# A change to a kernel

A Trainium2 kernel in Tile. Each change is traced through the code before it is run; then its result is given, and at the end why.

## The inputs

From the reference program:

~~~python
kernel_name = 'mk_cond_seq_d4_seqx_r4_36b2bd'
~~~

The reference program's inputs, by name, type and shape:

~~~text
x: float32 [64, 64, 256]
cond_256: float32 [64, 64]
L0_cond_norm_w: float32 [256, 64]
L0_cond_up_w: float32 [2048, 256]
L0_cond_down_w: float32 [256, 1024]
L1_cond_attn_gamma_w: float32 [256, 64]
L1_cond_attn_beta_w: float32 [256, 64]
L1_cond_W_q: float32 [256, 256]
L1_cond_W_k: float32 [256, 256]
L1_cond_W_v: float32 [256, 256]
L1_cond_W_o: float32 [256, 256]
L1_cond_attn_alpha_w: float32 [256, 64]
L1_cond_ffn_gamma_w: float32 [256, 64]
L1_cond_ffn_beta_w: float32 [256, 64]
L1_cond_gate_w: float32 [1024, 256]
L1_cond_hidden_w: float32 [1024, 256]
L1_cond_out_w: float32 [256, 1024]
L1_cond_out_b: float32 [256]
L1_cond_ffn_alpha_w: float32 [256, 64]
L2_cond_weight: float32 [256]
L2_cond_bias: float32 [256]
L2_cond_lin_w: float32 [256, 64]
L2_cond_lin_b: float32 [256]
L3_cond_Wd: float32 [128, 256]
L3_cond_bd: float32 [128]
L3_cond_Wu: float32 [256, 128]
L3_cond_bu: float32 [256]
L3_cond_Wdd: float32 [32768, 64]
L3_cond_bdd: float32 [32768]
L3_cond_Wdu: float32 [32768, 64]
L3_cond_bdu: float32 [32768]
~~~

## The kernel

This version passes the check below.

~~~python
from contextlib import ExitStack
import concourse.bass as bass
import concourse.tile as tile
from concourse import mybir
from concourse.masks import make_identity
from concourse._compat import with_exitstack
F32 = mybir.dt.float32
F32R = mybir.dt.float32r
BF16 = mybir.dt.bfloat16
AF = mybir.ActivationFunctionType
ALU = mybir.AluOpType
AX = mybir.AxisListType
PSUM = bass.MemoryType.PSUM
DRAM = bass.MemoryType.DRAM
P = 128
NB = 64
L = 64
D = 256
NTOK = NB * L
T = 512
NBLK = NTOK // T
BB = T // L
TT = T // P
FF = 1024
BN = 128
SEQ = ("clsxol", "2lms0", "31")
LAG = {0: [], 1: [], 2: [], 3: [0, 1]}
BW = {k: 1 for k in range(-8, 0)}
G, PTS, WL, PL = 2, 3, 3, 6
X1 = 5
MAGIC = 12582912.0
V_NORM, V_AG, V_AB, V_AA, V_FG, V_FB, V_FA, V_LIN = range(8)
@with_exitstack
def tile_kernel(ctx: ExitStack, tc, xT, x, condT, cw, upT, downT, qkvT, woT, ghT, outT_w,
                vecs, rows, g1, g2, gb, out):
    nc = tc.nc
    const = ctx.enter_context(tc.tile_pool(name="const", bufs=1))
    wts = ctx.enter_context(tc.tile_pool(name="wts", bufs=1))
    main = ctx.enter_context(tc.tile_pool(name="main", bufs=1))
    dram = ctx.enter_context(tc.tile_pool(name="dram", bufs=1, space=DRAM))
    x1d = dram.tile([NTOK, D], F32, name="x1d")
    x2d = dram.tile([NTOK, D], F32, name="x2d")
    alphad = dram.tile([3, NB, D], F32, name="alphad")
    s1d = dram.tile([2, NB, 128, BN], F32, name="s1d")
    s2d = dram.tile([2, NB, 64, D], F32, name="s2d")
    pools = {}
    side = ExitStack()
    pools["kv"] = side.enter_context(tc.tile_pool(name="kv", bufs=1, side="right"))
    phase = ExitStack()
    pools["a"] = phase.enter_context(tc.tile_pool(name="a", bufs=1))
    pools["ps"] = phase.enter_context(tc.tile_pool(name="psa", bufs=1, space=PSUM))
    pools["tags"] = dict(mm=8)
    uid = [0]
    def bank(tag):
        uid[0] += 1
        tags = pools["tags"]
        if tag not in tags:
            tag = "mm"
        return pools["ps"].tile([P, 512], F32, tag=tag, bufs=tags[tag], name=f"{tag}_{uid[0]}")
    def block(name):
        return main.tile([P, TT, D], F32, tag="x1", bufs=X1, name=name)
    def tok(ap, i):
        return ap[i * T:(i + 1) * T, :].rearrange("(t p) d -> p t d", p=P)
    def mm3(out, l, r, first, last):
        nc.tensor.matmul(out, lhsT=l[0], rhs=r[0], start=first, stop=False)
        nc.tensor.matmul(out, lhsT=l[0], rhs=r[1], start=False, stop=False)
        nc.tensor.matmul(out, lhsT=l[1], rhs=r[0], start=False, stop=last)
    def b3(ap):
        return ap.rearrange("p (b l) -> p b l", l=L)
    zero = const.tile([P, P], BF16, name="zero")
    nc.vector.memset(zero, 0.0)
    def warm(n):
        if n:
            wb = bank("mm")
            for _ in range(n):
                nc.tensor.matmul(wb, lhsT=zero, rhs=zero.unsqueeze(1).broadcast_to([P, 4, P]), start=True, stop=True)
    ident = const.tile([P, P], F32, name="ident")
    make_identity(nc, ident)
    nhalf = const.tile([P, TT], F32, name="nhalf")
    nc.gpsimd.memset(nhalf, -0.5)
    ct = const.tile([P, NB], F32, name="ct")
    for s in range(2):
        nc.sync.dma_start(out=ct[s * 64:(s + 1) * 64], in_=condT)
    gl = [pools["a"].tile([P, P], F32R, name=f"gl{k}") for k in range(2)]
    gf = main.tile([P, P], F32, tag="xg", bufs=2, name="gf")
    nc.vector.memset(gf, 0.0)
    for s in range(2):
        h = slice(s * 64, (s + 1) * 64)
        nc.vector.tensor_scalar(gf[h, h], ct[h], 0.1, None, ALU.mult)
    nc.scalar.copy(gl[0], gf)
    nc.vector.tensor_tensor(gl[1], gf, gl[0].bitcast(F32), ALU.subtract)
    cv = const.tile([P, 8, 2, NB], F32, name="cv")
    vc = const.tile([P, 7, 2], F32, name="vc")
    w2 = const.tile([P, 2], F32, name="w2")
    par = const.tile([P, 2], F32, name="par")
    def bc(v, c, i):
        return cv[:, v, c, i * BB:(i + 1) * BB].unsqueeze(2).broadcast_to([P, BB, L])
    def cond_vector(cwv):
        pb = bank("mm")
        for c in range(2):
            nc.tensor.matmul(pb[:, c * NB:(c + 1) * NB], lhsT=cwv[:, c * P:(c + 1) * P], rhs=ct[0:64],
                             start=True, stop=True)
        return pb[:, 0:2 * NB].rearrange("p (c b) -> p c b", c=2)
    def cond_norm():
        cwn = main.tile([64, D], F32, tag="st", bufs=2, name="cwn")
        nc.sync.dma_start(out=cwn, in_=cw[:, V_NORM, :])
        nc.vector.tensor_scalar(cv[:, V_NORM], cond_vector(cwn), 1.0, None, ALU.add)
    def cond_rest():
        part = const.tile([P, 1], mybir.dt.int32, name="part")
        nc.gpsimd.iota(part, pattern=[[0, 1]], base=0, channel_multiplier=1)
        pbit = const.tile([P, 1], mybir.dt.int32, name="pbit")
        nc.vector.tensor_scalar(pbit, part, 16, None, ALU.bitwise_and)
        pf = const.tile([P, 1], F32, name="pf")
        nc.vector.tensor_copy(pf, pbit)
        nc.vector.tensor_scalar(par[:, 1:2], pf, 1.0 / 16.0, None, ALU.mult)
        nc.vector.tensor_scalar(par[:, 0:1], pf, -1.0 / 16.0, 1.0, ALU.mult, ALU.add)
        nc.sync.dma_start(out=vc, in_=vecs)
        nc.vector.tensor_tensor(w2, vc[:, 1, :], vc[:, 1, :], ALU.mult)
        bo = main.tile([NB, D], F32, tag="junk", bufs=1, name="bo")
        nc.sync.dma_start(out=bo, in_=rows[0:1, :].broadcast_to([NB, D]))
        al = main.tile([NB, 3, D], F32, tag="xn", bufs=1, name="al")
        for v0 in (1, 5):
            n = min(4, 8 - v0)
            cwt = main.tile([64, 4, D], F32, tag="x1", bufs=X1, name=f"cwt{v0}")
            nc.sync.dma_start(out=cwt[:, :n], in_=cw[:, v0:v0 + n, :])
            for v in range(v0, v0 + n):
                src = cond_vector(cwt[:, v - v0])
                if v != V_LIN:
                    nc.vector.tensor_copy(cv[:, v], src)
                    continue
                th = main.tile([P, 2, NB], F32, tag="st", bufs=2, name="th")
                for c in range(2):
                    nc.scalar.activation(th[:, c], src[:, c], AF.Tanh, bias=vc[:, 3, c:c + 1])
                    nc.vector.tensor_scalar(th[:, c], th[:, c], vc[:, 2, c:c + 1], vc[:, 1, c:c + 1],
                                            ALU.add, ALU.mult)
                    nc.vector.tensor_scalar(cv[:, v, c], th[:, c], vc[:, 2, c:c + 1], None, ALU.add)
            for i, v in enumerate((V_AA, V_FA)):
                if v0 <= v < v0 + n:
                    pb = bank("mm")
                    nc.tensor.matmul(pb[:NB, :D], lhsT=ct[0:64], rhs=cwt[:, v - v0], start=True, stop=True)
                    nc.vector.tensor_copy(al[:, i], pb[:NB, :D])
        nc.vector.tensor_tensor(al[:, 2], al[:, 1], bo, ALU.mult)
        nc.gpsimd.dma_start(out=alphad.rearrange("v b d -> b v d"), in_=al)
    def split_steps(hi, lo, src, kc, n, step, eng=nc.vector):
        v = src.rearrange("(c p) n -> p c n", p=P)
        for c in range(kc):
            for j in range(0, n, step):
                uid[0] += 1
                st = main.tile([P, 512], F32, tag="st", bufs=2, name=f"st{uid[0]}")
                nc.sync.dma_start(out=st[:, :step], in_=v[:, c, j:j + step])
                nc.scalar.copy(hi[:, c, j:j + step], st[:, :step])
                eng.tensor_tensor(lo[:, c, j:j + step], st[:, :step],
                                        hi[:, c, j:j + step].bitcast(F32), ALU.subtract)
                yield True
    def two(pool, name, kc, n):
        return [pool.tile([P, kc, n], F32R, name=f"{name}{k}") for k in range(2)]
    qkv = two(wts, "qkv", 2, 3 * D)
    wo = two(wts, "wo", 2, D)
    ENG = (nc.vector, nc.vector)
    def rsqrt(ss, scale, eps, name, n=TT):
        ms = main.tile([P, TT], F32, tag="ms", bufs=2, name=f"ms_{name}")
        nc.gpsimd.tensor_scalar(ms[:, :n], ss, scale, eps, ALU.mult, ALU.add)
        rs = main.tile([P, TT], F32, tag="rs", bufs=2, name=f"rs_{name}")
        nc.gpsimd.tensor_tensor(rs[:, :n], ms[:, :n], nhalf[:, :n], ALU.pow)
        return rs
    def rms(xb, name):
        ss = main.tile([P, TT], F32, tag="ss", bufs=2, name=f"ss{name}")
        for t in range(TT):
            junk = main.tile([P, D], F32, tag="junk", bufs=1, name=f"junk{name}_{t}")
            nc.scalar.activation(junk, xb[:, t], AF.Square, accum_out=ss[:, t:t + 1])
        return rsqrt(ss, 1.0 / D, 1e-6, name)
    def parts(name):
        return [main.tile([P, 2, T], F32R, tag=k, bufs=2, name=f"{k}{name}") for k in ("xh", "xl")]
    def split(hl, c, xs, eng=nc.vector):
        nc.scalar.copy(hl[0][:, c], xs)
        eng.tensor_tensor(hl[1][:, c], xs, hl[0][:, c].bitcast(F32), ALU.subtract)
    def norm_tm(xb, name):
        rs = rms(xb, name)
        xn = main.tile([P, TT, D], F32, tag="xn", bufs=1, name=f"xn{name}")
        for t in range(TT):
            nc.vector.tensor_scalar(xn[:, t], xb[:, t], rs[:, t:t + 1], None, ALU.mult)
        return xn, parts(name)
    def norm_fm(xn, hl, i, c, vg, vb, e1=nc.vector, e2=nc.vector):
        pt = bank("mm")
        for t in range(TT):
            nc.tensor.transpose(pt[:, t * P:(t + 1) * P], xn[:, t, c * P:(c + 1) * P], ident)
        uid[0] += 1
        xg = main.tile([P, T], F32, tag="xg", bufs=2, name=f"xg{uid[0]}")
        nc.vector.tensor_tensor(b3(xg), b3(pt), bc(vg, c, i), ALU.mult)
        e1.tensor_tensor(b3(xg), b3(xg), bc(vb, c, i), ALU.add)
        split(hl, c, xg, e2)
    def load_rows(which, tag, i):
        at = pools["bc"].tile([P, TT, D], F32, tag=tag, bufs=1, name=f"rows{which}_{i}")
        for h in range(2):
            src = alphad[which, i * BB:(i + 1) * BB, :].rearrange("(t h) d -> h t d", h=2)[h:h + 1]
            nc.sync.dma_start(out=at[h * 64:(h + 1) * 64], in_=src.broadcast_to([64, TT, D]))
        return at
    gen_left = [(g, sd, k) for g, sd in ((g1, s1d), (g2, s2d)) for k in range(32)]
    gen_made = []
    gen_loaded, gen_split_ = [], []
    def gen_load():
        if gen_left:
            g, sd, k = gen_left.pop(0)
            ks = slice(k * 512, (k + 1) * 512)
            uid[0] += 1
            gt = pools["a"].tile([P, 512], F32, tag="gt", bufs=3, name=f"gt{uid[0]}")
            nc.sync.dma_start(out=gt, in_=g[:, ks])
            gen_loaded.append((gt, sd.rearrange("s b x y -> (s b) (x y)")[:, ks]))
    def gen_split():
        if gen_loaded:
            gt, dst = gen_loaded.pop(0)
            uid[0] += 1
            hl = [pools["a"].tile([P, 512], F32R, tag=f"gs{k}", bufs=2, name=f"gs{k}_{uid[0]}") for k in range(2)]
            nc.scalar.copy(hl[0], gt)
            nc.gpsimd.tensor_tensor(hl[1], gt, hl[0].bitcast(F32), ALU.subtract)
            gen_split_.append((hl, dst))
    def gen_make():
        if gen_split_:
            hl, dst = gen_split_.pop(0)
            pb = bank("gen")
            mm3(pb, gl, hl, True, True)
            gen_made.append((pb, dst))
    def gen_store():
        if gen_made:
            pb, dst = gen_made.pop(0)
            uid[0] += 1
            stg = pools["a"].tile([P, 512], F32, tag="stg", bufs=2, name=f"stg{uid[0]}")
            nc.scalar.copy(stg, pb)
            nc.gpsimd.dma_start(out=dst, in_=stg)
    def gen():
        gen_split()
        gen_make()
        gen_store()
        gen_load()
    def l0(hooks):
        pool = pools["a"]
        up = two(pool, "up", 2, 2 * FF)
        wq = pool.tile([P, 8, D], BF16, name="wq")
        sa = const.tile([P, 2], F32, name="sa")
        sb = const.tile([P, 4], F32, name="sb")
        wm = sb[:, 1:2]
        blk, til = {}, {}
        def load_up(j):
            js = slice(j * 512, (j + 1) * 512)
            st = main.tile([P, 2, 512], F32, tag="x1", bufs=X1, name=f"upst{j}")
            nc.sync.dma_start(out=st, in_=upT.rearrange("(c p) n -> p c n", p=P)[:, :, js])
            for c in range(2):
                nc.scalar.copy(up[0][:, c, js], st[:, c])
                nc.vector.tensor_tensor(up[1][:, c, js], st[:, c], up[0][:, c, js].bitcast(F32), ALU.subtract)
        def ternary():
            dv = downT.rearrange("(f p) d -> p f d", p=P)
            ones = main.tile([P, P], F32, tag="junk", bufs=1, name="ones")
            nc.gpsimd.memset(ones, 1.0)
            wd = [block(f"wd{j}") for j in range(2)]
            for j in range(2):
                nc.sync.dma_start(out=wd[j], in_=dv[:, 4 * j:4 * j + 4, :])
                wj = main.tile([P, 4, D], F32, tag="xn", bufs=1, name=f"wj{j}")
                nc.scalar.activation(wj, wd[j], AF.Abs, accum_out=sa[:, j:j + 1])
            til["wd"] = wd
            til["ones"] = ones
        def ternary_rest():
            wd, ones = til.pop("wd"), til.pop("ones")
            nc.vector.tensor_tensor(sb[:, 0:1], sa[:, 0:1], sa[:, 1:2], ALU.add)
            pb = bank("mm")
            nc.tensor.matmul(pb[:, 0:1], lhsT=ones, rhs=sb[:, 0:1], start=True, stop=True)
            nc.vector.tensor_scalar(sb[:, 1:2], pb[:, 0:1], 1.0 / (FF * D), 1e-5, ALU.mult, ALU.max)
            nc.vector.reciprocal(sb[:, 2:3], sb[:, 1:2])
            for j in range(2):
                wj = main.tile([P, 4, D], F32, tag="xn", bufs=1, name=f"wk{j}")
                nc.vector.tensor_scalar(wj, wd[j], sb[:, 2:3], MAGIC, ALU.mult, ALU.add)
                nc.vector.tensor_scalar(wj, wj, -MAGIC, 1.0, ALU.add, ALU.min)
                nc.vector.tensor_scalar(wq[:, 4 * j:4 * j + 4, :], wj, -1.0, None, ALU.max)
        def prep(i, between=None):
            xf = pool.tile([P, 2, T], F32, tag="xf", bufs=1, name=f"xf{i}")
            nc.sync.dma_start(out=xf, in_=xT.rearrange("(c p) t -> p c t", p=P)[:, :, i * T:(i + 1) * T])
            hl = parts(f"l0_{i}")
            for c in range(2):
                xs = main.tile([P, T], F32, tag="xg", bufs=2, name=f"xs{i}_{c}")
                nc.vector.tensor_tensor(b3(xs), b3(xf[:, c]), bc(V_NORM, c, i), ALU.mult)
                split(hl, c, xs)
            if between:
                between()
            xt = block(f"xt{i}")
            nc.sync.dma_start(out=xt, in_=tok(x, i))
            blk[i] = [xt, rms(xt, f"l0_{i}"), hl, None]
        def upper(n, ch):
            i, t = divmod(n, TT)
            xt, rs, (xh, xl), _ = blk[i]
            ts = slice(t * P, (t + 1) * P)
            if ch == 0:
                til[n] = pool.tile([P, FF], F32, tag="h", bufs=2, name=f"h{n}")
            h = til[n]
            pg, pv = bank("up"), bank("up")
            for dst, off in ((pg, FF), (pv, 0)):
                o = slice(off + ch * 512, off + (ch + 1) * 512)
                for c in range(2):
                    mm3(dst, (xh[:, c, ts], xl[:, c, ts]), (up[0][:, c, o], up[1][:, c, o]), c == 0, c == 1)
            g = pool.tile([P, 512], F32, tag="g", bufs=2, name=f"g{n}_{ch}")
            nc.scalar.activation(g, pg, AF.Gelu, scale=rs[:, t:t + 1])
            nc.vector.scalar_tensor_tensor(h[:, ch * 512:(ch + 1) * 512], pv, rs[:, t:t + 1], g,
                                           ALU.mult, ALU.mult)
        def quant(n):
            h = til[n]
            am = pool.tile([P, 4], F32, tag="am", bufs=4, name=f"am{n}")
            nc.vector.tensor_reduce(am[:, 0:1], h, AX.X, ALU.max, apply_absolute_value=True)
            nc.vector.tensor_scalar(am[:, 1:2], am[:, 0:1], 1e-5, 1.0 / 127.0, ALU.max, ALU.mult)
            nc.vector.reciprocal(am[:, 2:3], am[:, 1:2])
            hm = pool.tile([P, FF], F32, tag="hm", bufs=1, name=f"hm{n}")
            nc.vector.tensor_scalar(hm, h, am[:, 2:3], MAGIC, ALU.mult, ALU.add)
            q = pool.tile([P, FF], BF16, tag="q", bufs=2, name=f"q{n}")
            nc.vector.tensor_scalar(q, hm, -MAGIC, 127.0, ALU.add, ALU.min)
            qt = pool.tile([P, 8, P], BF16, tag="qt", bufs=3, name=f"qt{n}")
            nc.sync.dma_start_transpose(out=qt, in_=q)
            til[n] = (am, qt)
        def lower(n):
            i, t = divmod(n, TT)
            am, qt = til.pop(n)
            if t == 0:
                blk[i][3] = block(f"x1_{i}")
            xt, x1 = blk[i][0], blk[i][3]
            nc.vector.tensor_scalar(am[:, 3:4], am[:, 1:2], wm, None, ALU.mult)
            py = bank("mm")
            for f in range(8):
                nc.tensor.matmul(py[:, :D], lhsT=qt[:, f, :], rhs=wq[:, f, :], start=f == 0, stop=f == 7)
            nc.vector.scalar_tensor_tensor(x1[:, t], py[:, :D], am[:, 3:4], xt[:, t], ALU.mult, ALU.add)
            if t == TT - 1:
                nc.gpsimd.dma_start(out=tok(x1d, i), in_=x1)
                del blk[i]
        acts = dict(w=lambda: warm(1), W=lambda: warm(5), l=gen_load, s=gen_split, m=gen_make, o=gen_store, c=cond_norm)
        for j in range(4):
            acts[str(j)] = lambda j=j: load_up(j)
        acts["x"] = lambda: prep(0, lambda: [acts[k]() for k in SEQ[1]])
        for k in SEQ[0]:
            acts[k]()
        N = NBLK * TT
        for n in range(N + 2):
            if n < N:
                if n != 1:
                    upper(n, 0)
                    gen()
                if n == 0:
                    for k in SEQ[2]:
                        acts[k]()
                    upper(1, 0)
                    gen()
                    ternary()
                upper(n, 1)
                if n == 1:
                    ternary_rest()
                gen()
                if n % TT == 1 and n // TT + 1 < NBLK:
                    prep(n // TT + 1)
                quant(n)
            for hook in hooks.get(n, ()):
                hook()
            for j in LAG.get(n, [n - 2]):
                lower(j)
    ablk, units = {}, {}
    def a_start(i):
        x1 = block(f"ax1_{i}")
        nc.sync.dma_start(out=x1, in_=tok(x1d, i))
        ablk[i] = dict(x1=x1, n=norm_tm(x1, f"a{i}"))
    def a_norm(i, c, e1=nc.vector, e2=nc.vector):
        norm_fm(*ablk[i]["n"], i, c, V_AG, V_AB, e1, e2)
    def a_val(i, tp):
        kv, vx = pools["kv"], pools["vx"]
        xh, xl = ablk[i]["n"][1]
        pv = bank("mm")
        for u in range(2):
            ts = slice((2 * tp + u) * P, (2 * tp + u + 1) * P)
            for c in range(2):
                mm3(pv[:, u * D:(u + 1) * D], (xh[:, c, ts], xl[:, c, ts]),
                    (qkv[0][:, c, 2 * D:], qkv[1][:, c, 2 * D:]), c == 0, c == 1)
        for e in range(2):
            nc.scalar.copy(vx[:, 2 * tp:2 * tp + 2, e, :, e * 16:(e + 1) * 16],
                           pv.rearrange("p (u e h d) -> p u e h d", u=2, e=2, d=16)[:, :, e])
        if tp == 0:
            return
        vb = kv.tile([P, TT, 2, 8, 32], F32, tag="vb", bufs=2, name=f"vb{i}")
        for e in range(2):
            for h in range(2):
                nc.sync.dma_start(out=vb[e * 64:(e + 1) * 64, :, h], in_=vx[h * 64:(h + 1) * 64, :, e])
        ablk[i]["vb"] = vb
        ablk[i]["qf"] = kv.tile([P, 2, T], F32, tag="qf", bufs=2, name=f"qf{i}")
        ablk[i]["kb"] = kv.tile([P, 2, BB, 2, L], F32, tag="kb", bufs=2, name=f"kb{i}")
    def a_qk(i, m, which):
        xh, xl = ablk[i]["n"][1]
        dst = bank("mm")
        o = slice(which * D + m * P, which * D + (m + 1) * P)
        for c in range(2):
            mm3(dst, (qkv[0][:, c, o], qkv[1][:, c, o]), (xh[:, c], xl[:, c]), c == 0, c == 1)
        if which == 0:
            nc.scalar.copy(ablk[i]["qf"][:, m], dst)
        else:
            for e in range(2):
                nc.scalar.activation(ablk[i]["kb"][:, m, :, e, :], b3(dst), AF.Copy, scale=par[:, e:e + 1])
    def a_ahead(i, k):
        [lambda: a_norm(i, 0, *ENG), lambda: a_norm(i, 1, *ENG), lambda: a_val(i, 0), lambda: a_val(i, 1),
         lambda: a_qk(i, 0, 1), lambda: a_qk(i, 0, 0), lambda: a_qk(i, 1, 1), lambda: a_qk(i, 1, 0)][k]()
    def a_score(n):
        i, tp, j = n // 8, n // 4 % 2, n % 4
        pool = pools["b"]
        qf, kb = ablk[i]["qf"], ablk[i]["kb"]
        pS = bank("S")
        js = slice(32 * j, 32 * (j + 1))
        for u in range(2):
            for m in range(2):
                for h in range(2):
                    b = 4 * tp + 2 * u + h
                    nc.tensor.matmul(pS[h * 64:(h + 1) * 64, (2 * u + m) * P:(2 * u + m + 1) * P],
                                     lhsT=qf[js, m, b * L:(b + 1) * L],
                                     rhs=kb[js, m, b].rearrange("p e l -> p (e l)"),
                                     start=True, stop=True, tile_position=(32 * j, 64 * h))
        if j == 0:
            ablk[i]["rz"] = pool.tile([P, 4, 4, 2], F32, tag="rz", bufs=2, name=f"rz{n}")
        rz = ablk[i]["rz"]
        sv = b3(pS)
        mx = pool.tile([P, 2, 8], F32, tag="mx", bufs=3, name=f"mx{n}")
        nc.vector.tensor_reduce(mx[:, 0], sv, AX.X, ALU.max)
        ex = pool.tile([P, 512], F32, tag="ex", bufs=2, name=f"ex{n}")
        nc.vector.tensor_tensor(b3(ex), sv, mx[:, 0].unsqueeze(2).broadcast_to([P, 8, L]), ALU.subtract)
        pe = pool.tile([P, 512], F32, tag="pe", bufs=3, name=f"pe{n}")
        nc.scalar.activation(pe, ex, AF.Exp, scale=0.25)
        nc.vector.tensor_reduce(mx[:, 1], b3(pe), AX.X, ALU.add)
        nc.vector.reciprocal(rz[:, :, j], mx[:, 1].rearrange("p (a h) -> p a h", h=2))
        units[n] = (pe, rz)
    def a_turn(n):
        pe, rz = units[n]
        pT = bank("pT")
        for a in range(4):
            nc.tensor.transpose(pT[:, a * P:(a + 1) * P], pe[:, a * P:(a + 1) * P], ident)
        pts = pools["b"].tile([P, 512], F32, tag="pts", bufs=PTS, name=f"pts{n}")
        nc.scalar.copy(pts, pT)
        units[n] = (pts, rz)
    def a_weigh(n):
        i, tp = n // 8, n // 4 % 2
        pool = pools["b"]
        pts, rz = zip(*(units.pop(n + e) for e in range(G)))
        if n % 4 == 0:
            ablk[i]["po"] = bank("po")
        po, vb = ablk[i]["po"], ablk[i]["vb"]
        for u in range(2):
            for m in range(2):
                for h in range(2):
                    o = (2 * u + m) * P + h * 64
                    for e in range(G):
                        j = n % 4 + e
                        nc.tensor.matmul(po[32 * j:32 * (j + 1), o:o + 64],
                                         lhsT=vb[:, 2 * tp + u, h, 4 * m + j, :], rhs=pts[e][:, o:o + 64],
                                         start=True, stop=True, tile_position=(0, 32 * j))
        if (n + G) % 4:
            return
        n, rz = n + G - 1, rz[0]
        rp = pool.tile([P, 32, 16], F32, tag="rp", bufs=1, name=f"rp{n}")
        nc.scalar.copy(rp, rz.rearrange("p a j h -> p (a j h)").unsqueeze(2).broadcast_to([P, 32, 16]))
        pr = bank("mm")
        for a in range(4):
            nc.tensor.transpose(pr[:, a * P:(a + 1) * P], rp[:, 8 * a:8 * a + 8].rearrange("p h d -> p (h d)"), ident)
        of = pool.tile([P, 512], F32, tag="of", bufs=1, name=f"of{n}")
        nc.scalar.copy(of, po)
        nc.vector.tensor_tensor(of, of, pr, ALU.mult)
        oh = pool.tile([P, 512], F32R, tag="oh", bufs=3, name=f"oh{n}")
        ol = pool.tile([P, 512], F32R, tag="ol", bufs=3, name=f"ol{n}")
        nc.scalar.copy(oh, of)
        (nc.vector if n == 8 * NBLK - 1 else nc.gpsimd).tensor_tensor(ol, of, oh.bitcast(F32), ALU.subtract)
        units[n] = (oh, ol)
    def a_project(n):
        i, tp = n // 8, n // 4 % 2
        oh, ol = (o.rearrange("p (u c q) -> p u c q", u=2, c=2) for o in units.pop(n))
        if tp == 0:
            ablk[i]["x2"] = block(f"ax2_{i}")
        x1, at, x2 = ablk[i]["x1"], ablk[i]["at"], ablk[i]["x2"]
        py = bank("mm")
        for u in range(2):
            for c in range(2):
                mm3(py[:, u * D:(u + 1) * D], (oh[:, u, c], ol[:, u, c]), (wo[0][:, c], wo[1][:, c]),
                    c == 0, c == 1)
        dst = x2[:, 2 * tp:2 * tp + 2]
        nc.vector.tensor_tensor(dst, py.rearrange("p (t d) -> p t d", d=D), at[:, 2 * tp:2 * tp + 2], ALU.mult)
        nc.gpsimd.tensor_tensor(dst, dst, x1[:, 2 * tp:2 * tp + 2], ALU.add)
        if tp == 1:
            nc.gpsimd.dma_start(out=tok(x2d, i), in_=x2)
            del ablk[i]
    fblk, fun = {}, {}
    def f_start(i):
        x2 = block(f"fx2_{i}")
        nc.sync.dma_start(out=x2, in_=tok(x2d, i))
        fblk[i] = dict(x2=x2, n=norm_tm(x2, f"f{i}"))
    def f_norm(i, c):
        norm_fm(*fblk[i]["n"], i, c, V_FG, V_FB)
    def f_rows(i):
        fblk[i]["at"] = load_rows(1, "alpha", i)
        ab = load_rows(2, "ab", i)
        x2 = fblk[i]["x2"]
        for tp in range(TT // 2):
            s = slice(2 * tp, 2 * tp + 2)
            nc.gpsimd.tensor_tensor(x2[:, s], x2[:, s], ab[:, s], ALU.add)
    def f_products(n):
        i, f = divmod(n, 8)
        gh = pools["gh"]
        xh, xl = fblk[i]["n"][1]
        pg, pv = bank("gh"), bank("gh")
        for dst, off in ((pg, 0), (pv, FF)):
            o = slice(off + f * P, off + (f + 1) * P)
            for c in range(2):
                mm3(dst, (gh[0][:, c, o], gh[1][:, c, o]), (xh[:, c], xl[:, c]), c == 0, c == 1)
        return pg, pv
    def f_keep(n):
        kv = pools["kv"]
        if n == 0:
            fun["room"] = (kv.tile([P, 4, T], F32, tag="kb", bufs=2, name="keep0"),
                           kv.tile([P, 2, T], F32, tag="qf", bufs=2, name="keep1"))
        room = fun["room"]
        fun[n] = (room[0][:, 2 * n], room[0][:, 2 * n + 1]) if n < 2 else (room[1][:, 0], room[1][:, 1])
        for dst, src in zip(fun[n], f_products(n)):
            nc.scalar.copy(dst, src)
    def f_inner(n):
        pool = pools["b"]
        pg, pv = fun.pop(n) if n in fun else f_products(n)
        sg = pool.tile([P, T], F32, tag="pe", bufs=3, name=f"sg{n}")
        nc.scalar.activation(sg, pg, AF.Silu)
        hh = pool.tile([P, T], F32, tag="ex", bufs=2, name=f"hh{n}")
        nc.vector.tensor_tensor(hh, pv, sg, ALU.mult)
        h_hi = pool.tile([P, T], F32R, tag="oh", bufs=3, name=f"hhi{n}")
        nc.scalar.copy(h_hi, hh)
        h_lo = pool.tile([P, T], F32R, tag="ol", bufs=3, name=f"hlo{n}")
        nc.vector.tensor_tensor(h_lo, hh, h_hi.bitcast(F32), ALU.subtract)
        fun[n] = (h_hi, h_lo)
    def f_outer(n):
        i, f = divmod(n, 8)
        h_hi, h_lo = fun.pop(n)
        wout = pools["wout"]
        if f == 0:
            fblk[i]["acc"] = [bank("acc") for _ in range(2)]
        acc = fblk[i]["acc"]
        for t in range(TT):
            ts = slice(t * P, (t + 1) * P)
            mm3(acc[t // 2][:, (t % 2) * D:(t % 2 + 1) * D], (h_hi[:, ts], h_lo[:, ts]),
                (wout[0][:, f], wout[1][:, f]), f == 0 and t % 2 == 0, f == 7 and t % 2 == 1)
    def f_residual(i):
        pool = pools["c"]
        B = fblk[i]
        x2, at = B["x2"], B["at"]
        x3 = block(f"x3_{i}")
        st = pool.tile([P, TT, 6], F32, tag="bst", bufs=2, name=f"bst{i}")
        mv = pool.tile([P, TT, 2], F32, tag="bmv", bufs=2, name=f"bmv{i}")
        for tp in range(TT // 2):
            s = slice(2 * tp, 2 * tp + 2)
            nc.vector.tensor_tensor(x3[:, s], B["acc"][tp].rearrange("p (t d) -> p t d", d=D), at[:, s], ALU.mult)
        for tp in range(TT // 2):
            s = slice(2 * tp, 2 * tp + 2)
            nc.vector.tensor_tensor(x3[:, s], x3[:, s], x2[:, s], ALU.add)
            for t in (2 * tp, 2 * tp + 1):
                nc.vector.bn_stats(st[:, t], x3[:, t])
                nc.vector.bn_aggr(mv[:, t], st[:, t])
        rs = rsqrt(mv[:, :, 1], 1.0, 1e-5, f"ln{i}")
        for t in range(TT):
            nc.vector.tensor_scalar(x3[:, t], x3[:, t], mv[:, t, 0:1], rs[:, t:t + 1], ALU.subtract, ALU.mult)
        fblk[i] = dict(x3=x3)
    def f_weights(i):
        pool = pools["c"]
        fblk[i]["wd"], fblk[i]["wu"] = [], []
        for k in range(2):
            bs = slice(i * BB + 4 * k, i * BB + 4 * k + 4)
            wd = pool.tile([P, 4, 2, BN], F32, tag="wd", bufs=4, name=f"wd{i}_{k}")
            for c in range(2):
                nc.sync.dma_start(out=wd[:, :, c, :], in_=s1d[c, bs].rearrange("b d n -> d b n"))
            wu = pool.tile([P, 4, D], F32, tag="wu", bufs=4, name=f"wu{i}_{k}")
            for s in range(2):
                nc.sync.dma_start(out=wu[s * 64:(s + 1) * 64], in_=s2d[s, bs].rearrange("b n d -> n b d"))
            bias = pools["bias"]
            for w, row in ((wd.rearrange("p b c n -> p b (c n)"), bias[:, 0]), (wu, bias[:, 1])):
                nc.gpsimd.tensor_tensor(w, w, row.unsqueeze(1).broadcast_to([P, 4, D]), ALU.add)
            fblk[i]["wd"].append(wd)
            fblk[i]["wu"].append(wu)
    def f_adapt(i, c):
        B = fblk[i]
        if c == 0:
            B["x4"] = pools["c"].tile([P, 2, T], F32, tag="x4", bufs=2, name=f"x4_{i}")
        pt = bank("mm")
        for t in range(TT):
            nc.tensor.transpose(pt[:, t * P:(t + 1) * P], B["x3"][:, t, c * P:(c + 1) * P], ident)
        nc.vector.scalar_tensor_tensor(b3(B["x4"][:, c]), b3(pt), w2[:, c:c + 1], bc(V_LIN, c, i),
                                       ALU.mult, ALU.add)
    def f_down(i):
        B = fblk[i]
        pd = bank("mm")
        for b in range(BB):
            bl = slice(b * L, (b + 1) * L)
            for c in range(2):
                for s in range(2):
                    nc.tensor.matmul(pd[s * 64:(s + 1) * 64, bl], lhsT=B["wd"][b // 4][:, b % 4, c, s * 64:(s + 1) * 64],
                                     rhs=B["x4"][:, c, bl], start=c == 0, stop=c == 1, tile_position=(0, 64 * s))
        B["dn"] = pools["c"].tile([P, T], F32, tag="dn", bufs=1, name=f"dn{i}")
        nc.scalar.activation(B["dn"], pd, AF.Relu, bias=vc[:, 5, 0:1])
    def f_up(i):
        B = fblk.pop(i)
        yo = pools["c"].tile([P, 2, T], F32, tag="yo", bufs=1, name=f"yo{i}")
        for c in range(2):
            pu = bank("mm")
            for b in range(BB):
                bl = slice(b * L, (b + 1) * L)
                for s in range(2):
                    o = c * P + s * 64
                    nc.tensor.matmul(pu[s * 64:(s + 1) * 64, bl], lhsT=B["wu"][b // 4][:, b % 4, o:o + 64],
                                     rhs=B["dn"][:, bl], start=True, stop=True, tile_position=(0, 64 * s))
            nc.vector.scalar_tensor_tensor(yo[:, c], pu, vc[:, 4, c:c + 1], B["x4"][:, c], ALU.add, ALU.add)
            nc.sync.dma_start(out=out[c * P:(c + 1) * P, i * T:(i + 1) * T], in_=yo[:, c])
    def f_last(i):
        pool = pools["c"]
        B = fblk.pop(i)
        x2, at = B["x2"], B["at"]
        x3 = block(f"x3_{i}")
        H = T // 2
        st = pool.tile([P, TT, 6], F32, tag="bst", bufs=2, name=f"bst{i}")
        mv = pool.tile([P, TT, 2], F32, tag="bmv", bufs=2, name=f"bmv{i}")
        x4 = pool.tile([P, 2, T], F32, tag="x4", bufs=2, name=f"x4_{i}")
        rss = []
        for k in range(2):
            s = slice(2 * k, 2 * k + 2)
            nc.vector.tensor_tensor(x3[:, s], B["acc"][k].rearrange("p (t d) -> p t d", d=D), at[:, s], ALU.mult)
            nc.vector.tensor_tensor(x3[:, s], x3[:, s], x2[:, s], ALU.add)
            for t in (2 * k, 2 * k + 1):
                nc.vector.bn_stats(st[:, t], x3[:, t])
                nc.vector.bn_aggr(mv[:, t], st[:, t])
            rss.append(rsqrt(mv[:, s, 1], 1.0, 1e-5, f"ln{i}_{k}", 2))
        f_down(i - 1)
        f_up(i - 1)
        dn = pool.tile([P, T], F32, tag="dn", bufs=1, name=f"dn{i}")
        yo = pool.tile([P, 2, T], F32, tag="yo", bufs=1, name=f"yo{i}")
        for k in range(2):
            hs = slice(k * H, (k + 1) * H)
            for u in range(2):
                t = 2 * k + u
                nc.vector.tensor_scalar(x3[:, t], x3[:, t], mv[:, t, 0:1], rss[k][:, u:u + 1], ALU.subtract, ALU.mult)
            pt = bank("gh")
            for c in range(2):
                for u in range(2):
                    nc.tensor.transpose(pt[:, c * H + u * P:c * H + (u + 1) * P],
                                        x3[:, 2 * k + u, c * P:(c + 1) * P], ident)
            for c in range(2):
                nc.vector.scalar_tensor_tensor(
                    b3(x4[:, c, hs]), b3(pt[:, c * H:(c + 1) * H]), w2[:, c:c + 1],
                    cv[:, V_LIN, c, i * BB + 4 * k:i * BB + 4 * k + 4].unsqueeze(2).broadcast_to([P, 4, L]),
                    ALU.mult, ALU.add)
        for k in range(2):
            hs = slice(k * H, (k + 1) * H)
            pd = bank("mm")
            for b in range(4):
                bl = slice((4 * k + b) * L, (4 * k + b + 1) * L)
                for c in range(2):
                    for s in range(2):
                        nc.tensor.matmul(pd[s * 64:(s + 1) * 64, b * L:(b + 1) * L],
                                         lhsT=B["wd"][k][:, b, c, s * 64:(s + 1) * 64], rhs=x4[:, c, bl],
                                         start=c == 0, stop=c == 1, tile_position=(0, 64 * s))
            nc.scalar.activation(dn[:, hs], pd[:, :H], AF.Relu, bias=vc[:, 5, 0:1])
            pu = bank("gh")
            for b in range(4):
                bl = slice((4 * k + b) * L, (4 * k + b + 1) * L)
                for c in range(2):
                    for s in range(2):
                        o = c * P + s * 64
                        nc.tensor.matmul(pu[s * 64:(s + 1) * 64, c * H + b * L:c * H + (b + 1) * L],
                                         lhsT=B["wu"][k][:, b, o:o + 64], rhs=dn[:, bl],
                                         start=True, stop=True, tile_position=(0, 64 * s))
            for c in range(2):
                nc.vector.scalar_tensor_tensor(yo[:, c, hs], pu[:, c * H:(c + 1) * H], vc[:, 4, c:c + 1],
                                               x4[:, c, hs], ALU.add, ALU.add)
                nc.sync.dma_start(out=out[c * P:(c + 1) * P, i * T + k * H:i * T + (k + 1) * H], in_=yo[:, c, hs])
    vx = pools["vx"] = pools["kv"].tile([P, TT, 2, 8, 32], F32, name="vx")
    nc.gpsimd.memset(vx, 0.0)
    w_steps = [s for a in ((qkv[0], qkv[1], qkvT, 2, 3 * D, 256), (wo[0], wo[1], woT, 2, D, 256)) for s in (split_steps(*a),)]
    def weights():
        for s in w_steps:
            if next(s, None):
                return
    hooks = {4: [cond_rest]}
    for n in range(8, 16):
        hooks[n] = [weights]
    last = NBLK * TT
    hooks[last - 5] = [lambda: a_start(0)]
    hooks[last - 3] = [lambda: a_norm(0, 0), lambda: a_norm(0, 1)]
    hooks[last - 2] = [lambda: a_start(1)]
    hooks[last - 1] = [lambda: a_ahead(0, 2), lambda: a_ahead(0, 3), lambda: a_ahead(0, 4)]
    hooks[last] = [lambda: a_norm(1, 0), lambda: a_ahead(0, 5), lambda: a_norm(1, 1), lambda: a_ahead(0, 6), lambda: a_ahead(0, 7)]
    l0(hooks)
    phase.close()
    fw = ctx.enter_context(tc.tile_pool(name="fw", bufs=1, reuse_waits="tile"))
    pools["b"] = pools["bc"] = ctx.enter_context(tc.tile_pool(name="b", bufs=1, reuse_waits="tile"))
    phase = ExitStack()
    pools["ps"] = phase.enter_context(tc.tile_pool(name="psb", bufs=1, space=PSUM, reuse_waits="tile"))
    pools["tags"] = dict(S=2, pT=2, po=1, mm=3)
    pools["gh"] = two(fw, "gh", 2, 2 * FF)
    pools["wout"] = two(fw, "wout", 8, D)
    WE = nc.vector
    w_steps[:] = [split_steps(*pools["gh"], ghT, 2, 2 * FF, 512, WE), split_steps(*pools["wout"], outT_w, 8, D, 256, WE)]
    N = NBLK * 8
    KEPT = 3
    FN, FK, FI = (0, 1), (6, 9, 10), (N + 3, N + 4, N + 5)
    for n in range(N + 7):
        i, k = divmod(n, 8)
        if n < N:
            a_score(n)
            if i + 1 < NBLK:
                if n > 1:
                    a_ahead(i + 1, k)
            elif k in FN:
                f_norm(0, FN.index(k))
            if k == 3:
                if i + 2 < NBLK:
                    a_start(i + 2)
                elif i + 2 == NBLK:
                    f_start(0)
            if k == 5:
                ablk[i]["at"] = load_rows(0, "alpha", i)
            if 12 <= n < 44:
                weights()
        warm(BW.get(n - N, 0))
        if 0 <= n - 2 < N:
            a_turn(n - 2)
        if 0 <= n - WL < N and (n - WL + 1) % G == 0:
            a_weigh(n - WL - G + 1)
        if 0 <= n - PL < N and (n - PL) % 4 == 3:
            a_project(n - PL)
        if n - N + 8 in FK:
            f_keep(FK.index(n - N + 8))
        if n in FI:
            f_inner(FI.index(n))
    side.close()
    phase.close()
    pools["c"] = ctx.enter_context(tc.tile_pool(name="c", bufs=1, side="right", reuse_waits="tile"))
    pools["ps"] = ctx.enter_context(tc.tile_pool(name="psc", bufs=1, space=PSUM, reuse_waits="tile"))
    pools["tags"] = dict(acc=2, gh=4, mm=2)
    bias = pools["bias"] = pools["c"].tile([P, 2, D], F32, name="bias")
    gbt = main.tile([P, 4, D], F32, tag="xn", bufs=1, name="gbt")
    nc.sync.dma_start(out=gbt, in_=gb)
    for k in range(2):
        nc.vector.scalar_tensor_tensor(bias[:, k], gbt[:, 2 * k + 1], 0.1, gbt[:, 2 * k], ALU.mult, ALU.add)
    for n in range(N + 2):
        i, f = divmod(n, 8)
        if KEPT <= n < N:
            f_inner(n)
        if n == N:
            f_weights(NBLK - 1)
        f_outer(n - 2) if n >= 2 else None
        if f == 1 and 0 < i < NBLK:
            f_residual(i - 1)
            f_weights(i - 1)
        if i == NBLK:
            continue
        if f == 3:
            f_rows(i)
            if i + 1 < NBLK:
                f_start(i + 1)
        if i + 1 < NBLK and f in (5, 6):
            f_norm(i + 1, f - 5)
        if i > 0:
            if f in (4, 5):
                f_adapt(i - 1, f - 4)
            if f == 6 and i + 1 < NBLK:
                f_down(i - 1)
            if f == 7 and i + 1 < NBLK:
                f_up(i - 1)
    f_last(NBLK - 1)
def kernel(x, cond_256, L0_cond_norm_w, L0_cond_up_w, L0_cond_down_w, L1_cond_attn_gamma_w,
           L1_cond_attn_beta_w, L1_cond_W_q, L1_cond_W_k, L1_cond_W_v, L1_cond_W_o,
           L1_cond_attn_alpha_w, L1_cond_ffn_gamma_w, L1_cond_ffn_beta_w, L1_cond_gate_w,
           L1_cond_hidden_w, L1_cond_out_w, L1_cond_out_b, L1_cond_ffn_alpha_w, L2_cond_weight,
           L2_cond_bias, L2_cond_lin_w, L2_cond_lin_b, L3_cond_Wd, L3_cond_bd, L3_cond_Wu,
           L3_cond_bu, L3_cond_Wdd, L3_cond_bdd, L3_cond_Wdu, L3_cond_bdu):
    import numpy as np
    import concourse.bacc as bacc
    from concourse.bass_utils import run_bass_kernel_spmd
    def col(v):
        v = np.asarray(v)
        if v.shape[0] == P:
            return np.stack([v, v], axis=1)
        return v.reshape(2, P).T
    xa = np.asarray(x).reshape(NTOK, D)
    cws = [L0_cond_norm_w, L1_cond_attn_gamma_w, L1_cond_attn_beta_w, L1_cond_attn_alpha_w,
           L1_cond_ffn_gamma_w, L1_cond_ffn_beta_w, L1_cond_ffn_alpha_w, L2_cond_lin_w]
    wv = np.asarray(L1_cond_W_v).reshape(8, 2, 16, D).transpose(1, 0, 2, 3).reshape(D, D)
    qkvT = np.concatenate([np.asarray(L1_cond_W_q).T, np.asarray(L1_cond_W_k).T, wv.T], axis=1)
    ghT = np.concatenate([np.asarray(L1_cond_gate_w).T, np.asarray(L1_cond_hidden_w).T], axis=1)
    vecs = np.stack([col(v) for v in (L1_cond_out_b, L2_cond_weight, L2_cond_bias, L2_cond_lin_b,
                                      L3_cond_bu, L3_cond_bd, L3_cond_bu)], axis=1)
    def gmat(w, n0, n1):
        wt = np.asarray(w).reshape(n0, n1, 64).transpose(2, 1, 0).reshape(64, 2, n0 * n1 // 2)
        return wt.transpose(1, 0, 2).reshape(P, n0 * n1 // 2)
    down = [np.asarray(b).reshape(BN, 2, P).transpose(2, 1, 0).reshape(P, D) for b in (L3_cond_Wd, L3_cond_bdd)]
    upw = [np.asarray(b).reshape(D, BN).T for b in (L3_cond_Wu, L3_cond_bdu)]
    arrays = {
        "xT": xa.T, "x": xa, "condT": np.asarray(cond_256).T,
        "cw": np.stack([np.asarray(w).T for w in cws], axis=1),
        "upT": np.asarray(L0_cond_up_w).T, "downT": np.asarray(L0_cond_down_w).T,
        "qkvT": qkvT, "woT": np.asarray(L1_cond_W_o).T, "ghT": ghT,
        "outT_w": np.asarray(L1_cond_out_w).T, "vecs": vecs,
        "rows": np.asarray(L1_cond_out_b).reshape(1, D),
        "g1": gmat(L3_cond_Wdd, BN, D), "g2": gmat(L3_cond_Wdu, D, BN),
        "gb": np.stack(down + upw, axis=1),
    }
    arrays = {k: np.ascontiguousarray(v) for k, v in arrays.items()}
    nc = bacc.Bacc("TRN2", target_bir_lowering=False, num_devices=1)
    args = {k: nc.dram_tensor(f"in_{k}", v.shape, mybir.dt.from_np(v.dtype), kind="ExternalInput").ap()
            for k, v in arrays.items()}
    args["out"] = nc.dram_tensor("out_y", (D, NTOK), F32, kind="ExternalOutput").ap()
    with tile.TileContext(nc) as tc:
        tile_kernel(tc, **args)
    r = run_bass_kernel_spmd(nc, [{f"in_{k}": v for k, v in arrays.items()}], core_ids=[0])
    got = r.results[0]["out_y"]
    return np.ascontiguousarray(np.asarray(got).T.reshape(NB, L, D))
~~~

## The check

Each version is built for the chip and then run in the instruction-level simulator with its race detector on. The run must end, and the outputs must be finite and agree with the reference within bounds. A version can fail by a data race, a semaphore race, a deadlock, NaN or inf, wrong values, a read of memory that it has not written, or a refusal by the build. The simulator fills memory that was never written with NaN and refuses most reads of bytes that still belong to an earlier tile. Tile gives a tile its slot at its first write; tiles of one tag take their slots in the order in which the code first writes them, while other ready work may be reordered; a deadlock over slots is found when the kernel is built.

## Change 1, to the kernel above

~~~diff
--- before.py
+++ after.py
@@ -23,9 +23,8 @@
 TT = T // P
 FF = 1024
 BN = 128
-SEQ = ("clsxol", "2lms0", "31")
+SEQ = ("cx20ytgulsl", "", "31ms")
 LAG = {0: [], 1: [], 2: [], 3: [0, 1]}
-BW = {k: 1 for k in range(-8, 0)}
 G, PTS, WL, PL = 2, 3, 3, 6
 X1 = 5
 MAGIC = 12582912.0
@@ -67,28 +66,22 @@
         nc.tensor.matmul(out, lhsT=l[1], rhs=r[0], start=False, stop=last)
     def b3(ap):
         return ap.rearrange("p (b l) -> p b l", l=L)
-    zero = const.tile([P, P], BF16, name="zero")
-    nc.vector.memset(zero, 0.0)
-    def warm(n):
-        if n:
-            wb = bank("mm")
-            for _ in range(n):
-                nc.tensor.matmul(wb, lhsT=zero, rhs=zero.unsqueeze(1).broadcast_to([P, 4, P]), start=True, stop=True)
     ident = const.tile([P, P], F32, name="ident")
     make_identity(nc, ident)
     nhalf = const.tile([P, TT], F32, name="nhalf")
     nc.gpsimd.memset(nhalf, -0.5)
     ct = const.tile([P, NB], F32, name="ct")
-    for s in range(2):
-        nc.sync.dma_start(out=ct[s * 64:(s + 1) * 64], in_=condT)
+    nc.sync.dma_start(out=ct[0:64], in_=condT)
     gl = [pools["a"].tile([P, P], F32R, name=f"gl{k}") for k in range(2)]
-    gf = main.tile([P, P], F32, tag="xg", bufs=2, name="gf")
-    nc.vector.memset(gf, 0.0)
-    for s in range(2):
-        h = slice(s * 64, (s + 1) * 64)
-        nc.vector.tensor_scalar(gf[h, h], ct[h], 0.1, None, ALU.mult)
-    nc.scalar.copy(gl[0], gf)
-    nc.vector.tensor_tensor(gl[1], gf, gl[0].bitcast(F32), ALU.subtract)
+    def gen_start():
+        nc.sync.dma_start(out=ct[64:128], in_=condT)
+        gf = main.tile([P, P], F32, tag="st", bufs=2, name="gf")
+        nc.gpsimd.memset(gf, 0.0)
+        for s in range(2):
+            h = slice(s * 64, (s + 1) * 64)
+            nc.vector.tensor_scalar(gf[h, h], ct[h], 0.1, None, ALU.mult)
+        nc.scalar.copy(gl[0], gf)
+        nc.vector.tensor_tensor(gl[1], gf, gl[0].bitcast(F32), ALU.subtract)
     cv = const.tile([P, 8, 2, NB], F32, name="cv")
     vc = const.tile([P, 7, 2], F32, name="vc")
     w2 = const.tile([P, 2], F32, name="w2")
@@ -270,22 +263,32 @@
                 nc.vector.tensor_scalar(wj, wd[j], sb[:, 2:3], MAGIC, ALU.mult, ALU.add)
                 nc.vector.tensor_scalar(wj, wj, -MAGIC, 1.0, ALU.add, ALU.min)
                 nc.vector.tensor_scalar(wq[:, 4 * j:4 * j + 4, :], wj, -1.0, None, ALU.max)
-        def prep(i, between=None):
-            xf = pool.tile([P, 2, T], F32, tag="xf", bufs=1, name=f"xf{i}")
-            nc.sync.dma_start(out=xf, in_=xT.rearrange("(c p) t -> p c t", p=P)[:, :, i * T:(i + 1) * T])
-            hl = parts(f"l0_{i}")
-            for c in range(2):
-                xs = main.tile([P, T], F32, tag="xg", bufs=2, name=f"xs{i}_{c}")
-                nc.vector.tensor_tensor(b3(xs), b3(xf[:, c]), bc(V_NORM, c, i), ALU.mult)
-                split(hl, c, xs)
-            if between:
-                between()
-            xt = block(f"xt{i}")
+        def prep_x(i, part=None):
+            if part in (None, 0):
+                xf = pool.tile([P, 2, T], F32, tag="xf", bufs=1, name=f"xf{i}")
+                xs = [main.tile([P, T], F32, tag="xg", bufs=2, name=f"xs{i}_{c}") for c in range(2)]
+                blk[i] = [None, None, parts(f"l0_{i}"), None, xf, xs]
+            xf, xs = blk[i][4:]
+            hl = blk[i][2]
+            t0, t1 = {None: (0, T), 0: (0, P), 1: (P, T)}[part]
+            ts = slice(t0, t1)
+            nc.sync.dma_start(out=xf[:, :, ts], in_=xT.rearrange("(c p) t -> p c t", p=P)[:, :, i * T + t0:i * T + t1])
+            for c in range(2):
+                g = cv[:, V_NORM, c, (i * T + t0) // L:(i * T + t1) // L]
+                nc.vector.tensor_tensor(b3(xs[c][:, ts]), b3(xf[:, c, ts]),
+                                        g.unsqueeze(2).broadcast_to([P, (t1 - t0) // L, L]), ALU.mult)
+                nc.scalar.copy(hl[0][:, c, ts], xs[c][:, ts])
+                nc.vector.tensor_tensor(hl[1][:, c, ts], xs[c][:, ts], hl[0][:, c, ts].bitcast(F32), ALU.subtract)
+        def prep_t(i):
+            xt = blk[i][0] = block(f"xt{i}")
             nc.sync.dma_start(out=xt, in_=tok(x, i))
-            blk[i] = [xt, rms(xt, f"l0_{i}"), hl, None]
+            blk[i][1] = rms(xt, f"l0_{i}")
+        def prep(i):
+            prep_x(i)
+            prep_t(i)
         def upper(n, ch):
             i, t = divmod(n, TT)
-            xt, rs, (xh, xl), _ = blk[i]
+            xt, rs, (xh, xl) = blk[i][:3]
             ts = slice(t * P, (t + 1) * P)
             if ch == 0:
                 til[n] = pool.tile([P, FF], F32, tag="h", bufs=2, name=f"h{n}")
@@ -326,16 +329,16 @@
             if t == TT - 1:
                 nc.gpsimd.dma_start(out=tok(x1d, i), in_=x1)
                 del blk[i]
-        acts = dict(w=lambda: warm(1), W=lambda: warm(5), l=gen_load, s=gen_split, m=gen_make, o=gen_store, c=cond_norm)
+        acts = dict(l=gen_load, s=gen_split, m=gen_make, o=gen_store, c=cond_norm)
         for j in range(4):
             acts[str(j)] = lambda j=j: load_up(j)
-        acts["x"] = lambda: prep(0, lambda: [acts[k]() for k in SEQ[1]])
+        acts.update(g=gen_start, x=lambda: prep_x(0, 0), y=lambda: prep_x(0, 1), t=lambda: prep_t(0), u=lambda: upper(0, 0))
         for k in SEQ[0]:
             acts[k]()
         N = NBLK * TT
         for n in range(N + 2):
             if n < N:
-                if n != 1:
+                if n > 1:
                     upper(n, 0)
                     gen()
                 if n == 0:
@@ -715,7 +718,6 @@
                 ablk[i]["at"] = load_rows(0, "alpha", i)
             if 12 <= n < 44:
                 weights()
-        warm(BW.get(n - N, 0))
         if 0 <= n - 2 < N:
             a_turn(n - 2)
         if 0 <= n - WL < N and (n - WL + 1) % G == 0:
~~~

### Trace

1. The hunks in order.
   - Constants: `SEQ` becomes `("cx20ytgulsl", "", "31ms")`; `BW` goes.
   - Setup: `zero` and `warm` go. `ct[64:128]` and the fill of `gf`/`gl` move into `gen_start`; `gf` moves from tag "xg" to "st".
   - `prep` is split into `prep_x(i, part)` and `prep_t(i)`. Tags "xf", "xg", "xh", "xl", "x1", "ss" and list `blk[i]` are touched.
   - `upper` unpacks `blk[i][:3]`.
   - `acts` loses w and W and gains g, y, t, u; x now calls `prep_x(0, 0)`.
   - In the loop, `if n != 1` becomes `if n > 1`, so both `upper(0, 0)` and one `gen()` leave trip 0.
   - `warm(BW.get(...))` goes from the attention loop.

2. Removed names. `zero` was read only in `warm`; `warm` was called by the w and W acts and by the attention loop, and all three are gone. `BW` had one reader, also removed. The new `SEQ` letters are c x 2 0 y t g u l s l and 3 1 m s, all of which are keys of `acts`. No dangling name.

3. Does `cond_norm` run before all of `ct` is there? It uses `rhs=ct[0:64]`, filled by the remaining setup DMA. Later `cond_vector` calls and the `V_AA`/`V_FA` products also take `ct[0:64]`. Rows 64 to 127 are read only in `gen_start`, by `ct[h]` with s=1, after its own DMA. Closed.

4. `prep_x(0, 0)`: t0,t1 = 0,128. `g` is `cv[:, V_NORM, c, 0:2]`, broadcast to [P,2,64]; `b3(xs[c][:, 0:128])` is [P,2,64]. For part 1: 128..512, `g` = 2:8, [P,6,64] on both sides. For `part=None`, i=1: 8:16, [P,8,64]. The two parts cover all 512 columns of `xf`, `xs` and both `hl` tiles. `blk[i]` has six entries and `blk[i][4:]` yields exactly `xf, xs`. `lower` still uses indices 0 and 3. Engines and dtypes are those of `split`: a ScalarE copy into F32R, then a VectorE subtract of SBUF operands. Shapes close.

5. Slots of "xg", two buffers: `xs0_0` and `xs0_1` hold both until the subtracts of part 1. Between the parts come only `load_up(2)` and `load_up(0)`, which use "x1", and `gf` now sits in "st". "st" has two buffers: `cwn`, then `gf`; `cwn` is released after the two condition matmuls. For i=1 both `xs` take the freed slots, and each is written at its own c. No cycle.

6. Slots of "x1", five buffers: upst2, upst0, xt0, upst3, upst1, then wd0, wd1. The up staging tiles release after their splits. At n=1, xt0, wd0 and wd1 are live, `ternary_rest` frees the wd pair, and xt1 follows. At n=3, `lower(0)` takes `x1_0`. There is room.

7. `upper(0, 0)` in the prologue: pg reads up columns 1024:1536, loaded by "2"; pv reads 0:512, loaded by "0". `rs` comes from t, before u. Tokens 0:128 are ready from part 0. In trip 0, "31" precede `upper(0, 1)`, which needs 1536:2048 and 512:1024. `upper(1, 0)` reads columns 128:256, written by y. Each read has its writer. "h" has two buffers for h0 and h1. Closed.

8. `gl`: g stands before the first `gen_make`, which is m in `SEQ[2]`. The memset on GpSimd and the two block writes on VectorE touch one tile, so the framework orders them. Closed.

9. The gen pipeline has 64 pieces: 32 of `g1`, 32 of `g2`. Does every piece still get through all four stages? N = 8·4 = 32.
   - Before: trip 0 called `gen()` three times (after `upper(0,0)`, after `upper(1,0)`, after `upper(0,1)`), trip 1 once, trips 2..31 twice each: 3+1+60 = 64. The string acts added one o, so stores had 65 chances for 64 pieces.
   - After: trip 0 calls it twice, trip 1 once, trips 2..31 give 60: 63 calls. The string acts are l, s, l, m, s, with no o.

10. The queue by hand.
    - "lsl": load 1, split 1, load 2. "ms": make 1, split 2.
    - Call 1 (after `upper(1,0)`): `gen_split` finds `gen_loaded` empty; make 2; store 1; load 3.
    - Call 2: split 3, make 3, store 2, load 4.
    - Call k from 2 on: split k+1, make k+1, store k, load k+2.
    - Middle, call 32: split 33, make 33, store 32, load 34. So `s1d` is complete.
    - Call 62: make 63, store 62, load 64. Call 63, the last of trip 31: split 64, make 64, store 63, `gen_left` empty.
    Piece 64 stays in `gen_made`.

11. Could anything later drain it? `gen_store` is called only from `gen()` and act "o". "o" is in no string now; trips 32 and 33 skip the `if n < N` body; the hooks call `cond_rest`, `weights` and the attention functions only. After `l0(hooks)` comes `phase.close()`. Piece 64 is never stored.

12. Which bytes? Piece 64 is g2, k=31: columns 15872:16384 of `sd.rearrange("s b x y -> (s b) (x y)")` for `s2d` [2,64,64,256]. With y=256 that is x = 62 and 63, every y, for all 128 (s,b). `s2d` is a DRAM tile with no other writer, so these bytes are never written and the simulator holds NaN there.

13. Who reads them? `f_weights(i)`: `nc.sync.dma_start(out=wu[s * 64:(s + 1) * 64], in_=s2d[s, bs].rearrange("b n d -> n b d"))` takes n = 0..63, so partitions 62, 63, 126 and 127 of `wu` receive NaN for every block. GpSimd adds the bias and keeps NaN. `f_up` then uses `wu` as lhsT over all 128 partitions; NaN times any `dn` value, 0 from Relu included, is NaN, and the sum over K carries it to every output. `yo` and `out` are NaN.

14. Remaining places. The PSUM bank of piece 64 has a writer and no reader; its accessor finishes, so the slot can be released and `psb` can open. Removing `warm` from the attention loop only takes allocations out of "mm"; each removed tile had no reader. No deadlock or bank conflict is seen. SBUF shrinks by `zero`, and "st" is already 2 KiB per slot, so `gf` at 512 B adds nothing.

15. Weighing. One certain fault on every schedule: 63 stores for 64 pieces. Its cause is an unwritten DRAM stretch, which could also be named a read of unwritten memory; since such memory is filled with NaN, the form in which it would surface is NaN in `wu` and then in the output. The build should go through. Forecast: NaN, with the unwritten-read label as the next candidate.

Verdict before the run: it produces NaN or inf (chance of passing: 3 in 100).

### Result

The version produced NaN or inf.

~~~text
NonfiniteError: s2d_70 has 2048 nan elements, 3.125%
~~~

## Trying a fix

Steps 9 to 13 found it: piece 64 is never stored, leaving rows 62 and 63 of `s2d`. One `wu` load reads 64·4·256 = 65536 elements, 2·4·256 = 2048 unwritten: 3.125%. A 64th store is needed; `SEQ[2]` can supply it once piece 1 is made.

~~~diff
--- before.py
+++ after.py
@@ -24,5 +24,5 @@
 FF = 1024
 BN = 128
-SEQ = ("cx20ytgulsl", "", "31ms")
+SEQ = ("cx20ytgulsl", "", "31mso")
 LAG = {0: [], 1: [], 2: [], 3: [0, 1]}
 G, PTS, WL, PL = 2, 3, 3, 6
~~~

The added o stores piece 1, so call k of `gen` stores piece k+1 and call 63 stores piece 64 before `phase.close()`. Loads, splits and makes keep their order and already reach 64. The store takes the first of two `stg` slots and frees a PSUM bank earlier, so space does not grow. What remains is a fault in the split prologue that the NaN hid; steps 3 to 8, which hold, speak against it. Chance of passing: 93 in 100.

The patched version passed the check.

The pass confirms that one added store closes the fault, and that nothing behind it fails the check; the patched version was not run on a chip. The patch cures the fault: the rows that were left out are now written. It gives up nothing of the change beyond one more letter in `SEQ[2]`. A `gen_store()` after the loop, before `phase.close()`, would by the code serve as well.

## Why change 1 failed

The deciding rule comes from the code: each piece needs its own store before `phase.close()`. Before the change, the third `gen()` of trip 0 and the "o" in `SEQ[0]` protected it. The NaN comes from the simulator's fill.

A chip would be harmed too (not run): by the code, the adapter's up weights for those rows would be whatever DRAM held.

The trace in hindsight. The trace reached the cause. Steps 9 to 11 decided it, and step 12 located the bytes.

One forecast in step 15 is false: "the form in which it would surface is NaN in `wu` and then in the output". The message names `s2d_70`, the DRAM source, so the output NaN of step 13 was not shown by a run.

The recounts of steps 9 and 10 hold, among them 3+1+60 = 64 before the change, with the extra "o" making 65 store chances.

The pass of the patched version, which keeps the `prep_x` split and `gen_start`, supports the closings of steps 3 to 8. Step 14 names no second fault, and none showed. No step rested on left-out lines.

To carry over. When a change moves or drops calls that advance a software pipeline held in Python lists, count the calls of the last stage against the items and look for a drain after the loop.
